# A change to a kernel

A Trainium2 kernel in raw Bass. Each change is traced through the code before it is run; then its result is given, and at the end why.

## The inputs

From the reference program:

~~~python
kernel_name = 'mk_metaformer_d1_conv_nchw256_r4_3e5cf8'
_drawn_inputs = setup_inputs
def setup_inputs(seed: int=0):
    np.random.seed(seed)
    _w = jnp.asarray
    def _rec_inputs():
        import jax
        import jax.numpy as jnp
        _gk = jax.random.key(seed)
        x = -0.0002928 + 1 * jax.random.normal(jax.random.fold_in(_gk, 1), (4, 64, 16, 16), jnp.float32)
        return x
    x = _rec_inputs()
    def _L0_conv_setup():
        import jax, jax.numpy as jnp
        import numpy as np
        B, C, H, W = (4, 64, 16, 16)
        D = 16
        key = jax.random.key(seed)
        ks = jax.random.split(key, 7)
        s_in = 1.0 / np.sqrt(C)
        return {'x': jax.random.normal(ks[0], (B, C, H, W), dtype=jnp.float32), 'wq': jax.random.uniform(ks[1], (D, C), jnp.float32, -s_in, s_in), 'bq': jax.random.uniform(ks[2], (D,), jnp.float32, -s_in, s_in), 'wk': jax.random.uniform(ks[3], (D, C), jnp.float32, -s_in, s_in), 'bk': jax.random.uniform(ks[4], (D,), jnp.float32, -s_in, s_in), 'wv': jax.random.uniform(ks[5], (C, C), jnp.float32, -s_in, s_in), 'bv': jax.random.uniform(ks[6], (C,), jnp.float32, -s_in, s_in)}
    _L0_conv_all = _L0_conv_setup()
    _L0_conv_in = {k: v for k, v in _L0_conv_all.items() if k in ('wq', 'bq', 'wk', 'bk', 'wv', 'bv')}
    del _L0_conv_all
    def _L0_ffn_setup():
        import jax, jax.numpy as jnp
        import numpy as np
        TOP_K = 2
        LN_EPS = 1e-05
        key = jax.random.key(seed)
        ks = jax.random.split(key, 8)
        B, S, D, E, H = (16, 256, 64, 8, 256)
        x = jax.random.normal(ks[0], (B, S, D), dtype=jnp.float32)
        Wr = jax.random.normal(ks[1], (D, E), dtype=jnp.float32) * 0.1
        br = jnp.zeros((E,), dtype=jnp.float32)
        ln_g = jnp.ones((E, D), dtype=jnp.float32)
        ln_b = jnp.zeros((E, D), dtype=jnp.float32)
        W1 = jax.random.normal(ks[2], (E, D, H), dtype=jnp.float32) * (1.0 / np.sqrt(D))
        b1 = jnp.zeros((E, H), dtype=jnp.float32)
        W2 = jax.random.normal(ks[3], (E, H, D), dtype=jnp.float32) * (1.0 / np.sqrt(H))
        b2 = jnp.zeros((E, D), dtype=jnp.float32)
        return {'x': x, 'Wr': Wr, 'br': br, 'ln_g': ln_g, 'ln_b': ln_b, 'W1': W1, 'b1': b1, 'W2': W2, 'b2': b2}
    _L0_ffn_all = _L0_ffn_setup()
    _L0_ffn_in = {k: v for k, v in _L0_ffn_all.items() if k in ('Wr', 'br', 'ln_g', 'ln_b', 'W1', 'b1', 'W2', 'b2')}
    del _L0_ffn_all
    return {'x': x, 'L0_conv_wq': _L0_conv_in['wq'], 'L0_conv_bq': _L0_conv_in['bq'], 'L0_conv_wk': _L0_conv_in['wk'], 'L0_conv_bk': _L0_conv_in['bk'], 'L0_conv_wv': _L0_conv_in['wv'], 'L0_conv_bv': _L0_conv_in['bv'], 'L0_ffn_Wr': _L0_ffn_in['Wr'], 'L0_ffn_br': _L0_ffn_in['br'], 'L0_ffn_ln_g': _L0_ffn_in['ln_g'], 'L0_ffn_ln_b': _L0_ffn_in['ln_b'], 'L0_ffn_W1': _L0_ffn_in['W1'], 'L0_ffn_b1': _L0_ffn_in['b1'], 'L0_ffn_W2': _L0_ffn_in['W2'], 'L0_ffn_b2': _L0_ffn_in['b2']}
def setup_inputs(seed=0):
    import zlib
    import numpy as np
    out = dict(_drawn_inputs(seed))
    spreads = {'L0_ffn_br': (0.0, 0.1),
     'L0_ffn_ln_g': (1.0, 0.2),
     'L0_ffn_ln_b': (0.0, 0.1),
     'L0_ffn_b1': (0.0, 0.1),
     'L0_ffn_b2': (0.0, 0.1)}
    factors = {}
    for name, (base, spread) in spreads.items():
        noise = np.random.default_rng([zlib.crc32(name.encode()), seed]).standard_normal(out[name].shape)
        drawn = base * np.exp(spread * noise) if base else spread * noise
        out[name] = jnp.asarray(drawn.astype(out[name].dtype))
    for name, factor in factors.items():
        out[name] = (out[name] * factor).astype(out[name].dtype)
    return out
~~~

## The kernel

This version passes the check below. Parts that the changes do not touch are left out, as marked.

~~~python
from contextlib import ExitStack
import concourse.bass as bass
from concourse import mybir
F32 = mybir.dt.float32
F16 = mybir.dt.float16
U32 = mybir.dt.uint32
ALU = mybir.AluOpType
ACT = mybir.ActivationFunctionType
AX_X = mybir.AxisListType.X
P = 128
IMAGES, C, PIX = 4, 64, 256
D = 16
E, HID = 8, 256
HALVES = 2
IMG = IMAGES // HALVES
TOK = IMG * PIX
TILES = TOK // P
PT = PIX // P
J = HID // P
UNITS = E * J
CA = C + 1
DB = 32
QK = 3 * DB
EPS_C, EPS_T = 1e-6, 1e-5
SXA = 2.0 ** 4
SWA = 2.0 ** 4
SS = (SXA * SWA) ** 2
SX = 2.0 ** 8
SW = 2.0 ** 8
SG = 1.0
WARM = 12
RING = 9
ZB, YB = 4, 4
GB = 4
A_WQ, A_WK, A_WV, A_WR, A_BV, A_BQ, A_BK, A_END = 0, QK, 2 * QK, 2 * QK + C, 2 * QK + C + E, \
    2 * QK + 2 * C + E, 2 * QK + 2 * C + E + 1, 2 * QK + 2 * C + E + 2
F_G, F_B, F_B1, F_BR, F_END = 0, E, 2 * E, 2 * E + UNITS, 3 * E + UNITS
LAG = 6
SUM_END = 12
GZ = 4
G0, G1 = 14, 26
GLAG = 1
def z_bank(g):
    return g % (ZB if g >= GZ else ZB // 2)
def sum_on_pool(s):
    return s < SUM_END
def gated_before(g):
    return max(0, (g - LAG - GLAG) // J)
def count(which, g):
    return sum(1 for i in range(g + 1) if which(i))
def build_block(nc, x, attn_w, ffn_w, w1, w2, b2, out):
    with ExitStack() as ctx:
        def sb(name, shape, dt=F32):
            return ctx.enter_context(nc.sbuf_tensor(name, shape, dt))
        def sem(name):
            return ctx.enter_context(nc.semaphore(name))
        banks = ctx.enter_context(nc.psum_tensor("banks", [P, 8, 512], F32))
        BK = [[banks[:, 4 * h + i, :] for i in range(4)] for h in range(HALVES)]
# ... lines 59 to 66 left out
        ps_F = [[BK[h][(2, 1)[i]][:, 0:PIX] for i in range(IMG)] for h in range(HALVES)]
        ps_L = [BK[h][3][:, 0:TILES * E].rearrange("p (t e) -> p t e", t=TILES) for h in range(HALVES)]
        ps_z = [BK[h][i] for h in range(HALVES) for i in (1, 2)]
        ps_y = [BK[h][i][:, 0:TILES * C].rearrange("p (t c) -> p t c", t=TILES)
                for h in range(HALVES) for i in (0, 3)]
        X = sb("X", [P, IMAGES * PT, C])
        PA = sb("PA", [P, A_END])
        PF = sb("PF", [P, F_END])
        WA = sb("WA", [P, A_BV], F16)
        gS = sb("gS", [P, E])
        b1S = sb("b1S", [P, UNITS])
        B2F = sb("B2F", [C, E, C])
        B2S = sb("B2S", [C, E, C], F16)
        ones = sb("ones", [C, P], F16)
        BA = sb("BA", [QK, 2])
        warm = sb("warm", [1, 1])
        W1F = sb("W1F", [P, E, J, P])
        W1G = sb("W1G", [P, E, J, P])
        W1S = sb("W1S", [P, E, J, P], F16)
        W2F = sb("W2F", [P, UNITS, C])
        ident = sb("ident", [P, P])
# ... lines 88 to 90 left out
        def both(name, shape, dt=F32):
            return [sb(f"{name}{h}", shape, dt) for h in range(HALVES)]
# ... lines 93 to 96 left out
        XC = both("XC", [P, TILES, C])
# ... lines 98 to 100 left out
        QS = both("QS", [QK, TOK], F16)
        KS = both("KS", [QK, TOK], F16)
        XV = both("XV", [P, TILES, C])
        VH = both("VH", [P, TILES, CA], F16)
        VL = both("VL", [P, TILES, CA], F16)
        peak = both("peak", [P, TILES])
        nmax = both("nmax", [P, TILES])
        PR = both("PR", [P, TILES, PIX])
        PTH = both("PTH", [P, IMG, PT, PIX], F16)
        PTL = both("PTL", [P, IMG, PT, PIX], F16)
        rsum = both("rsum", [P, TILES])
        T = both("T", [P, TILES, C])
# ... lines 113 to 116 left out
        TC = both("TC", [P, TILES, C])
        X2 = both("X2", [P, TILES, 2, C])
        XH = both("XH", [P, TOK], F16)
        XL = both("XL", [P, TOK], F16)
        inv2 = both("inv2", [P, TILES])
        ratio = both("ratio", [P, TILES])
        LS = both("LS", [P, TILES, E])
        LG = both("LG", [P, TILES, E])
# ... lines 125 to 130 left out
        hot = both("hot", [P, 2, TILES, E])
        gate = both("gate", [P, TILES, E])
        part = both("part", [P, 2, TILES, E])
        acc = both("acc", [P, TILES, C])
        gated = sb("gated", [P, GB, TILES, C])
        H32 = sb("H32", [P, RING, TOK])
        x_in = [sem(f"x_in{h}") for h in range(HALVES)]
        attn_in = sem("attn_in")
# ... lines 139 to 143 left out
        ident_ready = sem("ident_ready")
        half_ready = sem("half_ready")
        zeros_ready = sem("zeros_ready")
        ones_ready = sem("ones_ready")
        iota_ready = sem("iota_ready")
        vec_step = sem("vec_step")
        WA_hi = sem("WA_hi")
# ... lines 151 to 154 left out
        b2_in = sem("b2_in")
        b2_hi = sem("b2_hi")
        b2_ready = sem("b2_ready")
# ... lines 158 to 160 left out
        W1_ready = sem("W1_ready")
# ... lines 162 to 204 left out
        logits_ready = sem("logits_ready")
# ... lines 206 to 208 left out
        z_ready = sem("z_ready")
        h32_ready = sem("h32_ready")
        layer2_done = sem("layer2_done")
        y_used = sem("y_used")
        summed = sem("summed")
        block = ctx.enter_context(nc.Block())
        @block.sync
        def _(sp):
            sp.dma_start(X[:, 0:TILES, :], x[:, 0:TILES, :]).then_inc(x_in[0], 16)
            sp.dma_start(B2F[:, :, :], b2).then_inc(b2_in, 16)
            sp.dma_start(X[:, TILES:2 * TILES, :], x[:, TILES:2 * TILES, :]).then_inc(x_in[1], 16)
            sp.dma_start(PF[:, :], ffn_w).then_inc(ffn_in, 16)
            sp.dma_start(W1F[:, 0:2, :, :], w1[:, 0:2, :, :]).then_inc(w1_in[0], 16)
            sp.dma_start(PA[:, :], attn_w).then_inc(attn_in, 16)
            sp.dma_start(W1F[:, 2:E, :, :], w1[:, 2:E, :, :]).then_inc(w1_in[1], 16)
            sp.dma_start(W2F[:, :, :], w2).then_inc(w2_in, 16)
            for h in range(HALVES):
                sp.wait_ge(summed, E * (h + 1))
                sp.dma_start(out[:, TILES * h:TILES * h + TILES, :], acc[h][:, :, :]).then_inc(out_done[h], 16)
            for h in range(HALVES):
                sp.wait_ge(out_done[h], 16)
        @block.gpsimd
        def _(pool):
            nc.gpsimd.memset(zeros[:, :], 0.0).then_inc(zeros_ready, 1)
            nc.gpsimd.memset(half[:, :], -0.5).then_inc(half_ready, 1)
            nc.gpsimd.memset(ident[:, :], 0.0).then_inc(pool_step, 1)
            pool.wait_ge(pool_step, 1)
            nc.gpsimd.affine_select(out=ident[:, :], in_=ident[:, :], compare_op=ALU.not_equal, fill=1.0,
                                    base=0, pattern=[[-1, P]], channel_multiplier=1)\
                .then_inc(ident_ready, 1)
            for h in range(HALVES):
                nc.gpsimd.memset(VH[h][:, :, C:CA], SXA * SWA)
                nc.gpsimd.memset(VL[h][:, :, C:CA], 0.0)
            nc.gpsimd.memset(ones[:, :], 1.0 / SW).then_inc(ones_ready, 1)
            for h in range(HALVES):
                pool.wait_ge(var1_ready, h + 1)
                pool.wait_ge(half_ready, 1)
                nc.gpsimd.tensor_tensor(rs1[h][:, :], base1[h][:, :], half[:, :], ALU.pow)\
                    .then_inc(rs1_ready, 1)
            for e in range(E):
                last = nc.gpsimd.memset(iota[:, e:e + 1], float(e))
            last.then_inc(iota_ready, 1)
            def scale_w1(q):
                pool.wait_ge(w1_in[min(q, 1)], 16)
                pool.wait_ge(gS_ready, 1)
                es = slice(2 * q, 2 * q + 2)
                nc.gpsimd.tensor_tensor(W1G[:, es, :, :].rearrange("p e j m -> p e (j m)"),
                                        W1F[:, es, :, :].rearrange("p e j m -> p e (j m)"),
                                        gS[:, es].unsqueeze(2).broadcast_to([P, 2, HID]),
                                        ALU.mult).then_inc(W1_scaled, 1)
            def rest_w1(q, before, done):
                pool.wait_ge(W1_hi, q + 1)
                pool.wait_ge(before, done)
                es = slice(2 * q, 2 * q + 2)
                nc.gpsimd.tensor_tensor(W1S[C:P, es, :, :], W1G[C:P, es, :, :], W1S[C:P, es, :, :],
                                        ALU.subtract).then_inc(W1_ready, 1)
            def negate_peaks(h, i):
                pool.wait_ge(peak_ready, IMG * h + i + 1)
                im = slice(PT * i, PT * i + PT)
                nc.gpsimd.tensor_scalar(nmax[h][:, im], peak[h][:, im], -1.0 / SS, None, ALU.mult)\
                    .then_inc(nmax_ready, 1)
            def add_bias(h):
                nc.gpsimd.tensor_tensor(XV[h][:, :, :], X[:, TILES * h:TILES * h + TILES, :],
                                        PA[:, A_BV:A_BV + C].unsqueeze(1).broadcast_to([P, TILES, C]),
                                        ALU.add).then_inc(xv_ready, 1)
            def second_pow(h, k, done):
                pool.wait_ge(var2_ready, h + 1)
                nc.gpsimd.tensor_tensor(rs2[h][:, k, :], base2[h][:, k, :], half[:, :], ALU.pow)\
                    .then_inc(done, 1)
            def sum_y(s):
                if sum_on_pool(s):
                    h = s // E
                    pool.wait_ge(y_used, s + 1)
                    if s % E > 0:
                        pool.wait_ge(summed, s)
                    before = T[h] if s % E == 0 else acc[h]
                    nc.gpsimd.tensor_tensor(acc[h][:, :, :], before[:, :, :], gated[:, s % GB, :, :], ALU.add)\
                        .then_inc(summed, 1)
            scale_w1(0)
            negate_peaks(0, 0)
            scale_w1(1)
# ... lines 290 to 295 left out
            rest_w1(1, W1_ready, 1)
            pool.wait_ge(W1_ready, 2)
            add_bias(1)
            scale_w1(3)
            second_pow(0, 0, rs2_ready)
            second_pow(0, 1, rs2b_ready)
            second_pow(1, 0, rs2_ready)
            rest_w1(2, rs2_ready, 2)
            pool.wait_ge(W1_ready, 3)
            second_pow(1, 1, rs2b_ready)
            rest_w1(3, rs2b_ready, 2)
            pool.wait_ge(W1_ready, 4)
            for s in range(SUM_END):
                sum_y(s)
        @block.scalar
        def _(act):
            act.wait_ge(attn_in, 16)
            nc.scalar.mul(WA[:, :], PA[:, 0:A_BV], SWA).then_inc(WA_hi, 1)
            def round_x1(h, i):
                act.wait_ge(xn_ps, IMG * h + i + 1)
                nc.scalar.copy(X1H[h][:, PIX * i:PIX * i + PIX], ps_xn[h][i]).then_inc(X1H_ready, 1)
            def split_w1(q):
                act.wait_ge(W1_scaled, q + 1)
                nc.scalar.copy(W1S[:, 2 * q:2 * q + 2, :, :], W1G[:, 2 * q:2 * q + 2, :, :]).then_inc(W1_hi, 1)
            def round_b2():
                act.wait_ge(b2_in, 16)
                nc.scalar.mul(B2S[:, :, :], B2F[:, :, :], SW).then_inc(b2_hi, 1)
            def round_q(h):
                act.wait_ge(BA_ready, 1)
                act.wait_ge(q_ps, h + 1)
                nc.scalar.activation(QS[h][:, :], ps_q[h][0:QK, :], ACT.Identity, bias=BA[:, 0:1])\
                    .then_inc(q_hi, 1)
# ... lines 328 to 339 left out
            def round_probs(h, i):
                act.wait_ge(PT_ps, IMG * h + i + 1)
                nc.scalar.copy(PTH[h][:, i, :, :], ps_PT[h][i].rearrange("p (t n) -> p t n", t=PT))\
                    .then_inc(PT_hi, 1)
            def round_values(h):
                act.wait_ge(V_ps, h + 1)
                nc.scalar.copy(VH[h][:, :, 0:C], ps_V[h]).then_inc(V_hi, 1)
            def gelu_table():
                nc.scalar.activation(warm[:, :], half[0:1, 0:1], ACT.Gelu)
            def round_x(h, i):
                act.wait_ge(F_ps, IMG * h + i + 1)
                nc.scalar.copy(XH[h][:, PIX * i:PIX * i + PIX], ps_F[h][i]).then_inc(XH_ready, 1)
            def tanh(h):
                act.wait_ge(gap_ready, h + 1)
                nc.scalar.activation(th[h][:, :], gap[h][:, :], ACT.Tanh, scale=0.5).then_inc(th_ready, 1)
            def gelu(g):
                u, r = g % UNITS, g % RING
                if g == 0:
                    act.wait_ge(b1_ready, 2)
                act.wait_ge(z_ready, g + 1)
                if g >= RING:
                    act.wait_ge(layer2_done, g - RING + 1)
                nc.scalar.activation(H32[:, r, :], ps_z[z_bank(g)], ACT.Gelu, bias=b1S[:, u:u + 1],
                                     scale=1.0 / (SX * SW)).then_inc(h32_ready, 1)
# ... lines 364 to 392 left out
            gelu(1)
            gelu(2)
            gelu(3)
            gelu(4)
            gelu(5)
            tanh(0)
            gelu(6)
            gelu(7)
            gelu(8)
            gelu(9)
            tanh(1)
            gelu(10)
            gelu(11)
            gelu(12)
            gelu(13)
            for g in range(G0, HALVES * UNITS):
                gelu(g)
        @block.vector
        def _(dve):
            chain = [0]
            def step(ins):
                chain[0] += 1
                ins.then_inc(vec_step, 1)
                dve.wait_ge(vec_step, chain[0])
            def center(out, src, m2):
                return nc.vector.tensor_tensor(out[:, :, :], src, m2[:, :, 0:1].broadcast_to([P, TILES, C]),
                                        ALU.subtract)
# ... lines 420 to 425 left out
            def first_stats(h):
                dve.wait_ge(x_in[h], 16)
                for t in range(TILES):
                    last = nc.vector.bn_stats(st[h][:, t, :], X[:, TILES * h + t, :])
                last.then_inc(st_ready, 1)
            def first_moments(h):
                dve.wait_ge(st_ready, h + 1)
                for t in range(TILES):
                    last = nc.vector.bn_aggr(mv[h][:, t, :], st[h][:, t, :])
                last.then_inc(mv_ready, 1)
            def first_variance(h):
                dve.wait_ge(mv_ready, h + 1)
                nc.vector.tensor_scalar(base1[h][:, :], mv[h][:, :, 1], EPS_C, SXA ** -2, ALU.add, ALU.mult)\
                    .then_inc(var1_ready, 1)
            def first_center(h):
                dve.wait_ge(mv_ready, h + 1)
                center(XC[h], X[:, TILES * h:TILES * h + TILES, :], mv[h]).then_inc(xc_ready, 1)
            def first_norm(h, i):
                dve.wait_ge(xc_ready, h + 1)
                dve.wait_ge(rs1_ready, h + 1)
                scale_twice(X1[h], XC[h], rs1[h], i).then_inc(x1_ready, 1)
# ... lines 447 to 453 left out
            def scale_gains():
                dve.wait_ge(ffn_in, 16)
                nc.vector.tensor_scalar(gS[:, :], PF[:, F_G:F_G + E], SW, None, ALU.mult)\
                    .then_inc(gS_ready, 1)
# ... lines 458 to 461 left out
                    .then_inc(X1L_ready, 1)
            def rest_b2():
                dve.wait_ge(b2_hi, 1)
                nc.vector.scalar_tensor_tensor(out=B2S[DB:C, :, :], in0=B2F[DB:C, :, :], scalar=SW,
                                               in1=B2S[DB:C, :, :], op0=ALU.mult, op1=ALU.subtract)\
                    .then_inc(b2_ready, 1)
            def rest_q(h):
                dve.wait_ge(BA_ready, 1)
                dve.wait_ge(q_hi, h + 1)
                nc.vector.scalar_tensor_tensor(out=QS[h][DB:2 * DB, :], in0=ps_q[h][DB:2 * DB, :],
                                               scalar=BA[DB:2 * DB, 0:1], in1=QS[h][DB:2 * DB, :],
                                               op0=ALU.add, op1=ALU.subtract).then_inc(q_ready, 1)
# ... lines 474 to 483 left out
            def peaks(h, i):
                dve.wait_ge(S_ps, IMG * h + i + 1)
                nc.vector.tensor_reduce(peak[h][:, PT * i:PT * i + PT], ps_S[h][i], AX_X, ALU.max)\
                    .then_inc(peak_ready, 1)
            def rest_values(h):
                dve.wait_ge(V_hi, h + 1)
                nc.vector.tensor_tensor(VL[h][:, :, 0:C], ps_V[h], VH[h][:, :, 0:C], ALU.subtract)\
                    .then_inc(V_ready, 1)
            def rest_probs(h, i):
                dve.wait_ge(PT_hi, IMG * h + i + 1)
                nc.vector.tensor_tensor(PTL[h][:, i, :, :], ps_PT[h][i].rearrange("p (t n) -> p t n", t=PT),
                                        PTH[h][:, i, :, :], ALU.subtract).then_inc(PT_ready, 1)
            def invert_sums(h):
                dve.wait_ge(O_ps, h + 1)
                nc.vector.reciprocal(rsum[h][:, :], ps_O[h][:, :, C]).then_inc(sums_ready, 1)
# ... lines 499 to 532 left out
            def route(h, stage):
                if stage == 0:
                    dve.wait_ge(rs2b_ready, h + 1)
                    step(nc.vector.reciprocal(inv2[h][:, :], rs2[h][:, 0, :]))
                    step(nc.vector.scalar_tensor_tensor(out=ratio[h][:, :], in0=rs2[h][:, 1, :],
                                                        scalar=1.0 / SWA, in1=inv2[h][:, :],
                                                        op0=ALU.mult, op1=ALU.mult))
                    dve.wait_ge(L_ps, h + 1)
                    step(nc.vector.tensor_tensor(LS[h][:, :, :], ps_L[h],
                                                 ratio[h][:, :].unsqueeze(2).broadcast_to([P, TILES, E]),
                                                 ALU.mult))
                    nc.vector.tensor_tensor(LG[h][:, :, :], LS[h][:, :, :],
                                            PF[:, F_BR:F_BR + E].unsqueeze(1).broadcast_to([P, TILES, E]),
                                            ALU.add).then_inc(logits_ready, 1)
                elif stage == 1:
                    dve.wait_ge(logits_ready, h + 1)
                    for t in range(TILES):
                        last = nc.vector.max(top[h][:, t, :], LG[h][:, t, :])
                    last.then_inc(top_ready, 1)
                elif stage == 2:
                    dve.wait_ge(top_ready, h + 1)
                    nc.vector.tensor_tensor(gap[h][:, :], top[h][:, :, 0], top[h][:, :, 1], ALU.subtract)\
                        .then_inc(gap_ready, 1)
                    for t in range(TILES):
                        last = nc.vector.max_index(topi[h][:, t, :], top[h][:, t, :], LG[h][:, t, :])
                    step(last)
                    nc.vector.tensor_copy(topf[h][:, :, :], topi[h][:, :, 0:2]).then_inc(topf_ready, 1)
                elif stage == 3:
                    dve.wait_ge(iota_ready, 1)
                    dve.wait_ge(topf_ready, h + 1)
                    for k in range(2):
                        nc.vector.tensor_tensor(hot[h][:, k, :, :],
                                                iota[:, :].unsqueeze(1).broadcast_to([P, TILES, E]),
                                                topf[h][:, :, k:k + 1].broadcast_to([P, TILES, E]),
                                                ALU.is_equal)
                    dve.wait_ge(th_ready, h + 1)
                    for k in range(2):
                        last = nc.vector.tensor_scalar(wab[h][:, k, :], th[h][:, :], (0.5 - k) * SG, 0.5 * SG,
                                                       ALU.mult, ALU.add)
                    last.then_inc(wab_ready, 1)
                elif stage == 4:
                    dve.wait_ge(wab_ready, h + 1)
                    for k in range(2):
                        last = nc.vector.tensor_tensor(part[h][:, k, :, :], hot[h][:, k, :, :],
                                                       wab[h][:, k, :].unsqueeze(2)
                                                       .broadcast_to([P, TILES, E]), ALU.mult)
                    step(last)
                    nc.vector.tensor_tensor(gate[h][:, :, :], part[h][:, 0, :, :], part[h][:, 1, :, :],
                                            ALU.add).then_inc(gate_ready, 1)
            def gate_y(s):
                h, e = s // E, s % E
                dve.wait_ge(layer2_done, J * (s + 1))
                if e == 0:
                    dve.wait_ge(gate_ready, h + 1)
                if s >= GB:
                    dve.wait_ge(summed, s - GB + 1)
                nc.vector.tensor_tensor(gated[:, s % GB, :, :], ps_y[s % YB],
                                        gate[h][:, :, e:e + 1].broadcast_to([P, TILES, C]), ALU.mult)\
                    .then_inc(y_used, 1)
            def sum_y(s):
                if not sum_on_pool(s):
                    h = s // E
                    dve.wait_ge(y_used, s + 1)
                    dve.wait_ge(summed, s)
                    nc.vector.tensor_tensor(acc[h][:, :, :], acc[h][:, :, :], gated[:, s % GB, :, :], ALU.add)\
                        .then_inc(summed, 1)
            first_stats(0)
            first_moments(0)
            first_variance(0)
# ... lines 602 to 653 left out
            route(0, 2)
            route(0, 3)
            route(0, 4)
            gate_y(0)
            gate_y(1)
            route(1, 0)
            route(1, 1)
            gate_y(2)
            route(1, 2)
            route(1, 3)
            gate_y(3)
            route(1, 4)
            for s in range(4, SUM_END):
                gate_y(s)
            for s in range(SUM_END, HALVES * E):
                gate_y(s)
                sum_y(s)
        @block.tensor
        def _(pe):
            def keep_warm(bank, n):
                for _ in range(n):
                    nc.tensor.matmul(bank, zeros[:, 0:P], zeros[:, :], start=True, stop=True)
# ... lines 676 to 678 left out
            def turn_x1(h, i):
                pe.wait_ge(x1_ready, IMG * h + i + 1)
                for t in range(PT):
                    last = nc.tensor.transpose(ps_xn[h][i][:, P * t:P * t + P],
                                               X1[h][:, PT * i + t, :, :].rearrange("p k c -> p (k c)"),
                                               ident[:, :])
                last.then_inc(xn_ps, 1)
# ... lines 686 to 734 left out
                                                   ident[:, :])
                last.then_inc(PT_ps, 1)
            def attend(h, i):
                pe.wait_ge(ones_ready, 1)
                pe.wait_ge(V_ready, h + 1)
                pe.wait_ge(PT_ready, IMG * h + i + 1)
                for t in range(PT):
                    k = PT * i + t
                    for m in range(PT):
                        ph = PTH[h][:, i, m, P * t:P * t + P]
                        pl = PTL[h][:, i, m, P * t:P * t + P]
                        vh, vl = VH[h][:, PT * i + m, :], VL[h][:, PT * i + m, :]
                        nc.tensor.matmul(ps_O[h][:, k, 0:CA], ph, vh, start=(m == 0), stop=False)
                        nc.tensor.matmul(ps_O[h][:, k, 0:CA], ph, vl, start=False, stop=False)
                        last = nc.tensor.matmul(ps_O[h][:, k, 0:CA], pl, vh, start=False, stop=(m == PT - 1))
                if i == IMG - 1:
                    last.then_inc(O_ps, 1)
# ... lines 752 to 759 left out
            def logits(h):
                pe.wait_ge(XL_ready, IMG * (h + 1))
                for t in range(TILES):
                    ts = slice(P * t, P * t + P)
                    last = two_parts(ps_L[h][:, t, :], WA[:, A_WR:A_WR + E], XH[h][:, ts], XL[h][:, ts])
                last.then_inc(L_ps, 1)
            def layer1(g):
                h, e, j = g // UNITS, (g % UNITS) // J, g % J
                pe.wait_ge(W1_ready, e // 2 + 1)
                if g in (0, GZ + 2):
                    pe.wait_ge(XL_ready, IMG if g == 0 else 2 * IMG)
                before = [n for n in range(g) if z_bank(n) == z_bank(g)]
                if before:
                    pe.wait_ge(h32_ready, before[-1] + 1)
                nc.tensor.matmul(ps_z[z_bank(g)], W1S[:, e, j, :], XH[h][:, :], start=True, stop=False)
                nc.tensor.matmul(ps_z[z_bank(g)], W1S[:, e, j, :], XL[h][:, :], start=False, stop=True)\
                    .then_inc(z_ready, 1)
            def layer2(g):
                u, j, s = g % UNITS, g % J, g // J
                if j == 0 and s >= YB:
                    pe.wait_ge(y_used, s - YB + 1)
                if j == 0 and s < YB and s % 2 == 1:
                    pe.wait_ge(logits_ready, s // 2 + 1)
                if g == 0:
                    pe.wait_ge(w2_in, 16)
                    pe.wait_ge(b2_ready, 1)
                if j == 0:
                    nc.tensor.matmul(ps_y[s % YB], ones[:, :],
                                     B2S[:, u // J, :].unsqueeze(1).broadcast_to([C, TILES, C]),
                                     start=True, stop=False, skip_group_check=True)
                pe.wait_ge(h32_ready, g + 1)
                for t in range(TILES):
                    last = nc.tensor.matmul(ps_y[s % YB][:, t, :], H32[:, g % RING, P * t:P * t + P], W2F[:, u, :],
                                            start=False, stop=(j == J - 1), skip_group_check=True)
                last.then_inc(layer2_done, 1)
            turn_x1(0, 0)
            turn_x1(0, 1)
            turn_x1(1, 0)
# ... lines 798 to 833 left out
            logits(0)
            layer1(2)
            layer1(3)
            layer1(4)
            layer1(5)
            layer1(6)
            layer2(0)
            logits(1)
            layer1(7)
            layer2(1)
            layer2(2)
            layer1(8)
            layer1(9)
            layer1(10)
            layer2(3)
            layer2(4)
            layer1(11)
            layer1(12)
            layer1(13)
            layer2(5)
            layer2(6)
            layer2(7)
            for g in range(G0, G1):
                layer1(g)
                layer2(g - LAG)
            layer1(26)
            layer1(27)
            layer2(20)
            layer1(28)
            layer2(21)
            layer1(29)
            layer1(30)
            layer2(22)
            layer1(31)
            layer2(23)
            layer2(24)
            layer2(25)
            layer2(26)
            layer2(27)
            layer2(28)
            layer2(29)
            layer2(30)
            layer2(31)
_OUTS = [((P, IMAGES * PT, C), 'float32')]
def laid_out(x, L0_conv_wq, L0_conv_bq, L0_conv_wk, L0_conv_bk, L0_conv_wv, L0_conv_bv, L0_ffn_Wr,
             L0_ffn_br, L0_ffn_ln_g, L0_ffn_ln_b, L0_ffn_W1, L0_ffn_b1, L0_ffn_W2, L0_ffn_b2):
    import numpy as np
    tokens = x.reshape(IMAGES, C, PT, P).transpose(3, 0, 2, 1).reshape(P, IMAGES * PT, C)
    a = np.zeros((P, A_END), np.float32)
    f = np.zeros((P, F_END), np.float32)
    for top in (0, C):
        rows = slice(top, top + C)
        for b in range(3):
            a[rows, A_WQ + DB * b:A_WQ + DB * b + D] = L0_conv_wq.T
            a[rows, A_WK + DB * b:A_WK + DB * b + D] = L0_conv_wk.T
        a[rows, A_WV:A_WV + C] = L0_conv_wv.T
        a[rows, A_WR:A_WR + E] = L0_ffn_Wr
        f[rows, F_G:F_G + E] = L0_ffn_ln_g.T
    f[0:C, F_B:F_B + E] = L0_ffn_ln_b.T
    for b in range(3):
        a[DB * b:DB * b + D, A_BQ] = L0_conv_bq
        a[DB * b:DB * b + D, A_BK] = L0_conv_bk
    a[:, A_BV:A_BV + C] = L0_conv_bv
    f[:, F_B1:F_B1 + UNITS] = L0_ffn_b1.reshape(UNITS, P).T
    f[:, F_BR:F_BR + E] = L0_ffn_br
    b2 = np.zeros((C, E, C), np.float32)
    b2[0] = b2[DB] = L0_ffn_b2
    w1 = L0_ffn_W1.transpose(1, 0, 2).reshape(1, C, E, J, P)
    w1 = np.concatenate([w1, w1]).reshape(P, E, J, P)
    w2 = L0_ffn_W2.reshape(UNITS, P, C).transpose(1, 0, 2)
    return {"x": tokens, "attn_w": a, "ffn_w": f, "w1": w1, "w2": w2, "b2": b2}
def kernel(**inputs):
# ... lines 906 to 911 left out
    for name, a in laid_out(**{k: _np.asarray(v) for k, v in inputs.items()}).items():
        a = _np.ascontiguousarray(a)
        arrays[f"in_{name}_dram"] = a
        args.append(nc.dram_tensor(f"in_{name}_dram", a.shape, _mybir.dt.from_np(a.dtype), kind="ExternalInput").ap())
    for i, (shape, dtype) in enumerate(_OUTS):
        dt = _mybir.dt.from_np(_np.dtype(dtype))
        args.append(nc.dram_tensor(f"out_{i}_dram", shape, dt, kind="ExternalOutput").ap())
# ... lines 919 to 923 left out
~~~

## The check

Each version is built for the chip and then run in the instruction-level simulator with its race detector on. The run must end, and the outputs must be finite and agree with the reference within bounds. A version can fail by a data race, a semaphore race, a deadlock, NaN or inf, wrong values, a read of memory that it has not written, or a refusal by the build. The simulator fills memory that was never written with NaN and refuses most reads of bytes that still belong to an earlier tile.

## Change 1, to the kernel above

~~~diff
--- before.py
+++ after.py
@@ -27,27 +27,20 @@
 SS = (SXA * SWA) ** 2
 SX = 2.0 ** 8
 SW = 2.0 ** 8
-SG = 1.0
+SG = 2.0 ** 10
+SB = 2.0 ** 8
+KG = 2 * E
 WARM = 12
-RING = 9
-ZB, YB = 4, 4
-GB = 4
+RING = 14
+ZB = 4
 A_WQ, A_WK, A_WV, A_WR, A_BV, A_BQ, A_BK, A_END = 0, QK, 2 * QK, 2 * QK + C, 2 * QK + C + E, \
     2 * QK + 2 * C + E, 2 * QK + 2 * C + E + 1, 2 * QK + 2 * C + E + 2
 F_G, F_B, F_B1, F_BR, F_END = 0, E, 2 * E, 2 * E + UNITS, 3 * E + UNITS
-LAG = 6
-SUM_END = 12
 GZ = 4
-G0, G1 = 14, 26
-GLAG = 1
+def g_bank(s):
+    return s % HALVES if s > 3 else 0
 def z_bank(g):
     return g % (ZB if g >= GZ else ZB // 2)
-def sum_on_pool(s):
-    return s < SUM_END
-def gated_before(g):
-    return max(0, (g - LAG - GLAG) // J)
-def count(which, g):
-    return sum(1 for i in range(g + 1) if which(i))
 def build_block(nc, x, attn_w, ffn_w, w1, w2, b2, out):
     with ExitStack() as ctx:
         def sb(name, shape, dt=F32):
@@ -67,17 +60,21 @@
         ps_F = [[BK[h][(2, 1)[i]][:, 0:PIX] for i in range(IMG)] for h in range(HALVES)]
         ps_L = [BK[h][3][:, 0:TILES * E].rearrange("p (t e) -> p t e", t=TILES) for h in range(HALVES)]
         ps_z = [BK[h][i] for h in range(HALVES) for i in (1, 2)]
-        ps_y = [BK[h][i][:, 0:TILES * C].rearrange("p (t c) -> p t c", t=TILES)
-                for h in range(HALVES) for i in (0, 3)]
+        ps_y = [BK[h][0] for h in range(HALVES)]
+        ps_G = [BK[h][3] for h in range(HALVES)]
+        ps_bias = [BK[1][0][:, PIX * h:PIX * h + PIX].rearrange("p (t c) -> p t c", t=TILES) for h in range(HALVES)]
+        ps_out = [BK[h][3][:, 0:TILES * C].rearrange("p (t c) -> p t c", t=TILES) for h in range(HALVES)]
         X = sb("X", [P, IMAGES * PT, C])
         PA = sb("PA", [P, A_END])
         PF = sb("PF", [P, F_END])
         WA = sb("WA", [P, A_BV], F16)
         gS = sb("gS", [P, E])
         b1S = sb("b1S", [P, UNITS])
-        B2F = sb("B2F", [C, E, C])
-        B2S = sb("B2S", [C, E, C], F16)
-        ones = sb("ones", [C, P], F16)
+        B2F = sb("B2F", [KG, C])
+        B2S = sb("B2S", [P, 2, C], F16)
+        identh = sb("identh", [P, P], F16)
+        fold = sb("fold", [P, C])
+        sel = sb("sel", [P, E, P], F16)
         BA = sb("BA", [QK, 2])
         warm = sb("warm", [1, 1])
         W1F = sb("W1F", [P, E, J, P])
@@ -131,8 +128,10 @@
         hot = both("hot", [P, 2, TILES, E])
         gate = both("gate", [P, TILES, E])
         part = both("part", [P, 2, TILES, E])
+        gcut = both("gcut", [P, TILES, P], F16)
+        gateT = both("gateT", [P, TOK], F16)
+        YS = both("YS", [P, TOK])
         acc = both("acc", [P, TILES, C])
-        gated = sb("gated", [P, GB, TILES, C])
         H32 = sb("H32", [P, RING, TOK])
         x_in = [sem(f"x_in{h}") for h in range(HALVES)]
         attn_in = sem("attn_in")
@@ -144,7 +143,11 @@
         ident_ready = sem("ident_ready")
         half_ready = sem("half_ready")
         zeros_ready = sem("zeros_ready")
-        ones_ready = sem("ones_ready")
+        identh_ready = sem("identh_ready")
+        fold_ready = sem("fold_ready")
+        sel_step = sem("sel_step")
+        sel_ready = sem("sel_ready")
+        cleared = sem("cleared")
         iota_ready = sem("iota_ready")
         vec_step = sem("vec_step")
         WA_hi = sem("WA_hi")
@@ -209,13 +212,23 @@
         z_ready = sem("z_ready")
         h32_ready = sem("h32_ready")
         layer2_done = sem("layer2_done")
-        y_used = sem("y_used")
-        summed = sem("summed")
+        gcut_hi = sem("gcut_hi")
+        gcut_ready = sem("gcut_ready")
+        gateT_ps = sem("gateT_ps")
+        gateT_ready = sem("gateT_ready")
+        bias_ps = sem("bias_ps")
+        bias_ready = sem("bias_ready")
+        G_ps = sem("G_ps")
+        hg_ready = sem("hg_ready")
+        ys_ready = sem("ys_ready")
+        out_ps = sem("out_ps")
+        acc_ready = sem("acc_ready")
         block = ctx.enter_context(nc.Block())
         @block.sync
         def _(sp):
             sp.dma_start(X[:, 0:TILES, :], x[:, 0:TILES, :]).then_inc(x_in[0], 16)
-            sp.dma_start(B2F[:, :, :], b2).then_inc(b2_in, 16)
+            for k in range(2):
+                sp.dma_start(B2F[E * k:E * k + E, :], b2[0, :, :]).then_inc(b2_in, 16)
             sp.dma_start(X[:, TILES:2 * TILES, :], x[:, TILES:2 * TILES, :]).then_inc(x_in[1], 16)
             sp.dma_start(PF[:, :], ffn_w).then_inc(ffn_in, 16)
             sp.dma_start(W1F[:, 0:2, :, :], w1[:, 0:2, :, :]).then_inc(w1_in[0], 16)
@@ -223,7 +236,7 @@
             sp.dma_start(W1F[:, 2:E, :, :], w1[:, 2:E, :, :]).then_inc(w1_in[1], 16)
             sp.dma_start(W2F[:, :, :], w2).then_inc(w2_in, 16)
             for h in range(HALVES):
-                sp.wait_ge(summed, E * (h + 1))
+                sp.wait_ge(acc_ready, h + 1)
                 sp.dma_start(out[:, TILES * h:TILES * h + TILES, :], acc[h][:, :, :]).then_inc(out_done[h], 16)
             for h in range(HALVES):
                 sp.wait_ge(out_done[h], 16)
@@ -239,7 +252,9 @@
             for h in range(HALVES):
                 nc.gpsimd.memset(VH[h][:, :, C:CA], SXA * SWA)
                 nc.gpsimd.memset(VL[h][:, :, C:CA], 0.0)
-            nc.gpsimd.memset(ones[:, :], 1.0 / SW).then_inc(ones_ready, 1)
+            nc.gpsimd.memset(B2S[:, :, :], 0.0).then_inc(cleared, 1)
+            for h in range(HALVES):
+                nc.gpsimd.memset(gcut[h][:, :, :], 0.0).then_inc(cleared, 1)
             for h in range(HALVES):
                 pool.wait_ge(var1_ready, h + 1)
                 pool.wait_ge(half_ready, 1)
@@ -248,6 +263,17 @@
             for e in range(E):
                 last = nc.gpsimd.memset(iota[:, e:e + 1], float(e))
             last.then_inc(iota_ready, 1)
+            pool.wait_ge(ident_ready, 1)
+            nc.gpsimd.tensor_copy(identh[:, :], ident[:, :]).then_inc(identh_ready, 1)
+            nc.gpsimd.tensor_tensor(fold[:, :], ident[:, 0:C], ident[:, C:P], ALU.add).then_inc(fold_ready, 1)
+            def select_rows():
+                nc.gpsimd.memset(sel[:, :, :], 0.0).then_inc(sel_step, 1)
+                for k in range(2):
+                    pool.wait_ge(sel_step, k + 1)
+                    last = nc.gpsimd.affine_select(out=sel[:, :, :], in_=sel[:, :, :], compare_op=ALU.not_equal,
+                                                   fill=1.0 / SG, base=-E * k, pattern=[[-1, E], [0, P]],
+                                                   channel_multiplier=1)
+                    last.then_inc(sel_step if k == 0 else sel_ready, 1)
             def scale_w1(q):
                 pool.wait_ge(w1_in[min(q, 1)], 16)
                 pool.wait_ge(gS_ready, 1)
@@ -275,15 +301,6 @@
                 pool.wait_ge(var2_ready, h + 1)
                 nc.gpsimd.tensor_tensor(rs2[h][:, k, :], base2[h][:, k, :], half[:, :], ALU.pow)\
                     .then_inc(done, 1)
-            def sum_y(s):
-                if sum_on_pool(s):
-                    h = s // E
-                    pool.wait_ge(y_used, s + 1)
-                    if s % E > 0:
-                        pool.wait_ge(summed, s)
-                    before = T[h] if s % E == 0 else acc[h]
-                    nc.gpsimd.tensor_tensor(acc[h][:, :, :], before[:, :, :], gated[:, s % GB, :, :], ALU.add)\
-                        .then_inc(summed, 1)
             scale_w1(0)
             negate_peaks(0, 0)
             scale_w1(1)
@@ -297,6 +314,7 @@
             pool.wait_ge(W1_ready, 2)
             add_bias(1)
             scale_w1(3)
+            select_rows()
             second_pow(0, 0, rs2_ready)
             second_pow(0, 1, rs2b_ready)
             second_pow(1, 0, rs2_ready)
@@ -304,9 +322,6 @@
             pool.wait_ge(W1_ready, 3)
             second_pow(1, 1, rs2b_ready)
             rest_w1(3, rs2b_ready, 2)
-            pool.wait_ge(W1_ready, 4)
-            for s in range(SUM_END):
-                sum_y(s)
         @block.scalar
         def _(act):
             act.wait_ge(attn_in, 16)
@@ -318,8 +333,9 @@
                 act.wait_ge(W1_scaled, q + 1)
                 nc.scalar.copy(W1S[:, 2 * q:2 * q + 2, :, :], W1G[:, 2 * q:2 * q + 2, :, :]).then_inc(W1_hi, 1)
             def round_b2():
-                act.wait_ge(b2_in, 16)
-                nc.scalar.mul(B2S[:, :, :], B2F[:, :, :], SW).then_inc(b2_hi, 1)
+                act.wait_ge(b2_in, 32)
+                act.wait_ge(cleared, 1)
+                nc.scalar.mul(B2S[0:KG, 0, :], B2F[:, :], SB).then_inc(b2_hi, 1)
             def round_q(h):
                 act.wait_ge(BA_ready, 1)
                 act.wait_ge(q_ps, h + 1)
@@ -352,6 +368,12 @@
             def tanh(h):
                 act.wait_ge(gap_ready, h + 1)
                 nc.scalar.activation(th[h][:, :], gap[h][:, :], ACT.Tanh, scale=0.5).then_inc(th_ready, 1)
+            def turn_gates(h):
+                act.wait_ge(gateT_ps, h + 1)
+                nc.scalar.copy(gateT[h][:, :], ps_G[h]).then_inc(gateT_ready, 1)
+            def copy_y(h):
+                act.wait_ge(layer2_done, UNITS * (h + 1))
+                nc.scalar.copy(YS[h][:, :], ps_y[h]).then_inc(ys_ready, 1)
             def gelu(g):
                 u, r = g % UNITS, g % RING
                 if g == 0:
@@ -393,20 +415,23 @@
             gelu(1)
             gelu(2)
             gelu(3)
+            tanh(0)
             gelu(4)
             gelu(5)
-            tanh(0)
             gelu(6)
+            turn_gates(0)
             gelu(7)
             gelu(8)
+            tanh(1)
             gelu(9)
-            tanh(1)
             gelu(10)
-            gelu(11)
-            gelu(12)
-            gelu(13)
-            for g in range(G0, HALVES * UNITS):
+            turn_gates(1)
+            for g in range(11, UNITS + 4):
                 gelu(g)
+            copy_y(0)
+            for g in range(UNITS + 4, HALVES * UNITS):
+                gelu(g)
+            copy_y(1)
         @block.vector
         def _(dve):
             chain = [0]
@@ -462,9 +487,8 @@
                     .then_inc(X1L_ready, 1)
             def rest_b2():
                 dve.wait_ge(b2_hi, 1)
-                nc.vector.scalar_tensor_tensor(out=B2S[DB:C, :, :], in0=B2F[DB:C, :, :], scalar=SW,
-                                               in1=B2S[DB:C, :, :], op0=ALU.mult, op1=ALU.subtract)\
-                    .then_inc(b2_ready, 1)
+                nc.vector.scalar_tensor_tensor(out=B2S[0:KG, 1, :], in0=B2F[:, :], scalar=SB, in1=B2S[0:KG, 0, :],
+                                               op0=ALU.mult, op1=ALU.subtract).then_inc(b2_ready, 1)
             def rest_q(h):
                 dve.wait_ge(BA_ready, 1)
                 dve.wait_ge(q_hi, h + 1)
@@ -579,23 +603,27 @@
                     step(last)
                     nc.vector.tensor_tensor(gate[h][:, :, :], part[h][:, 0, :, :], part[h][:, 1, :, :],
                                             ALU.add).then_inc(gate_ready, 1)
-            def gate_y(s):
-                h, e = s // E, s % E
-                dve.wait_ge(layer2_done, J * (s + 1))
-                if e == 0:
                     dve.wait_ge(gate_ready, h + 1)
-                if s >= GB:
-                    dve.wait_ge(summed, s - GB + 1)
-                nc.vector.tensor_tensor(gated[:, s % GB, :, :], ps_y[s % YB],
-                                        gate[h][:, :, e:e + 1].broadcast_to([P, TILES, C]), ALU.mult)\
-                    .then_inc(y_used, 1)
-            def sum_y(s):
-                if not sum_on_pool(s):
-                    h = s // E
-                    dve.wait_ge(y_used, s + 1)
-                    dve.wait_ge(summed, s)
-                    nc.vector.tensor_tensor(acc[h][:, :, :], acc[h][:, :, :], gated[:, s % GB, :, :], ALU.add)\
-                        .then_inc(summed, 1)
+                    dve.wait_ge(cleared, h + 2)
+                    nc.vector.tensor_copy(gcut[h][:, :, 0:E], gate[h][:, :, :]).then_inc(gcut_hi, 1)
+                    dve.wait_ge(gcut_hi, h + 1)
+                    nc.vector.tensor_tensor(gcut[h][:, :, E:KG], gate[h][:, :, :], gcut[h][:, :, 0:E],
+                                            ALU.subtract).then_inc(gcut_ready, 1)
+            def add_bias(h):
+                dve.wait_ge(bias_ps, h + 1)
+                nc.vector.scalar_tensor_tensor(out=T[h][:, :, :], in0=ps_bias[h], scalar=1.0 / (SG * SB),
+                                               in1=T[h][:, :, :], op0=ALU.mult, op1=ALU.add)\
+                    .then_inc(bias_ready, 1)
+            def weigh(s):
+                for g in range(J * s, J * s + J):
+                    dve.wait_ge(h32_ready, g + 1)
+                    dve.wait_ge(G_ps, s + 1)
+                    nc.vector.tensor_tensor(H32[:, g % RING, :], ps_G[g_bank(s)], H32[:, g % RING, :], ALU.mult)\
+                        .then_inc(hg_ready, 1)
+            def finish(h):
+                dve.wait_ge(out_ps, h + 1)
+                dve.wait_ge(bias_ready, h + 1)
+                nc.vector.tensor_tensor(acc[h][:, :, :], ps_out[h], T[h][:, :, :], ALU.add).then_inc(acc_ready, 1)
             first_stats(0)
             first_moments(0)
             first_variance(0)
@@ -654,20 +682,23 @@
             route(0, 2)
             route(0, 3)
             route(0, 4)
-            gate_y(0)
-            gate_y(1)
             route(1, 0)
             route(1, 1)
-            gate_y(2)
+            weigh(0)
             route(1, 2)
+            weigh(1)
             route(1, 3)
-            gate_y(3)
             route(1, 4)
-            for s in range(4, SUM_END):
-                gate_y(s)
-            for s in range(SUM_END, HALVES * E):
-                gate_y(s)
-                sum_y(s)
+            weigh(2)
+            add_bias(0)
+            weigh(3)
+            add_bias(1)
+            for s in range(4, E + 2):
+                weigh(s)
+            finish(0)
+            for s in range(E + 2, HALVES * E):
+                weigh(s)
+            finish(1)
         @block.tensor
         def _(pe):
             def keep_warm(bank, n):
@@ -735,7 +766,6 @@
                                                    ident[:, :])
                 last.then_inc(PT_ps, 1)
             def attend(h, i):
-                pe.wait_ge(ones_ready, 1)
                 pe.wait_ge(V_ready, h + 1)
                 pe.wait_ge(PT_ready, IMG * h + i + 1)
                 for t in range(PT):
@@ -774,24 +804,54 @@
                 nc.tensor.matmul(ps_z[z_bank(g)], W1S[:, e, j, :], XH[h][:, :], start=True, stop=False)
                 nc.tensor.matmul(ps_z[z_bank(g)], W1S[:, e, j, :], XL[h][:, :], start=False, stop=True)\
                     .then_inc(z_ready, 1)
-            def layer2(g):
-                u, j, s = g % UNITS, g % J, g // J
-                if j == 0 and s >= YB:
-                    pe.wait_ge(y_used, s - YB + 1)
-                if j == 0 and s < YB and s % 2 == 1:
-                    pe.wait_ge(logits_ready, s // 2 + 1)
-                if g == 0:
+            def turn_gates(h):
+                pe.wait_ge(identh_ready, 1)
+                pe.wait_ge(gcut_ready, h + 1)
+                for t in range(TILES):
+                    last = nc.tensor.matmul(ps_G[h][:, P * t:P * t + P], gcut[h][:, t, :], identh[:, :],
+                                            start=True, stop=True)
+                last.then_inc(gateT_ps, 1)
+            def biases(h):
+                pe.wait_ge(b2_ready, 1)
+                pe.wait_ge(gateT_ready, h + 1)
+                for t in range(TILES):
+                    for k in range(2):
+                        last = nc.tensor.matmul(ps_bias[h][:, t, :], gateT[h][:, P * t:P * t + P], B2S[:, k, :],
+                                                start=(k == 0), stop=(k == 1))
+                last.then_inc(bias_ps, 1)
+            def spread(s):
+                h, e = s // E, s % E
+                if s == 0:
+                    pe.wait_ge(sel_ready, 1)
+                pe.wait_ge(gateT_ready, h + 1)
+                before = [n for n in range(s) if g_bank(n) == g_bank(s)]
+                if before:
+                    pe.wait_ge(hg_ready, J * (before[-1] + 1))
+                if g_bank(s) == 1 and g_bank(s - 2) == 0:
+                    pe.wait_ge(gateT_ready, 2)
+                if s == E + 2:
+                    pe.wait_ge(acc_ready, 1)
+                nc.tensor.matmul(ps_G[g_bank(s)], sel[:, e, :], gateT[h][:, :], start=True, stop=True)\
+                    .then_inc(G_ps, 1)
+            def layer2(s):
+                h, e = s // E, s % E
+                if s == 0:
                     pe.wait_ge(w2_in, 16)
-                    pe.wait_ge(b2_ready, 1)
-                if j == 0:
-                    nc.tensor.matmul(ps_y[s % YB], ones[:, :],
-                                     B2S[:, u // J, :].unsqueeze(1).broadcast_to([C, TILES, C]),
-                                     start=True, stop=False, skip_group_check=True)
-                pe.wait_ge(h32_ready, g + 1)
+                if s == E:
+                    pe.wait_ge(bias_ready, 2)
+                for j in range(J):
+                    g = J * s + j
+                    pe.wait_ge(hg_ready, g + 1)
+                    nc.tensor.matmul(ps_y[h][C * j:C * j + C, :], W2F[:, J * e + j, :], H32[:, g % RING, :],
+                                     start=(e == 0), stop=(e == E - 1)).then_inc(layer2_done, 1)
+            def fold_y(h):
+                pe.wait_ge(fold_ready, 1)
+                pe.wait_ge(ys_ready, h + 1)
+                pe.wait_ge(hg_ready, J * (E + 1) if h == 0 else J * HALVES * E)
                 for t in range(TILES):
-                    last = nc.tensor.matmul(ps_y[s % YB][:, t, :], H32[:, g % RING, P * t:P * t + P], W2F[:, u, :],
-                                            start=False, stop=(j == J - 1), skip_group_check=True)
-                last.then_inc(layer2_done, 1)
+                    last = nc.tensor.matmul(ps_out[h][:, t, :], YS[h][:, P * t:P * t + P], fold[:, :],
+                                            start=True, stop=True)
+                last.then_inc(out_ps, 1)
             turn_x1(0, 0)
             turn_x1(0, 1)
             turn_x1(1, 0)
@@ -834,46 +894,39 @@
             logits(0)
             layer1(2)
             layer1(3)
+            logits(1)
             layer1(4)
             layer1(5)
+            turn_gates(0)
             layer1(6)
-            layer2(0)
-            logits(1)
             layer1(7)
-            layer2(1)
-            layer2(2)
+            spread(0)
             layer1(8)
             layer1(9)
+            spread(1)
+            turn_gates(1)
+            layer2(0)
             layer1(10)
-            layer2(3)
-            layer2(4)
+            spread(2)
             layer1(11)
-            layer1(12)
-            layer1(13)
-            layer2(5)
-            layer2(6)
-            layer2(7)
-            for g in range(G0, G1):
-                layer1(g)
-                layer2(g - LAG)
-            layer1(26)
-            layer1(27)
-            layer2(20)
-            layer1(28)
-            layer2(21)
-            layer1(29)
-            layer1(30)
-            layer2(22)
-            layer1(31)
-            layer2(23)
-            layer2(24)
-            layer2(25)
-            layer2(26)
-            layer2(27)
-            layer2(28)
-            layer2(29)
-            layer2(30)
-            layer2(31)
+            biases(0)
+            layer2(1)
+            biases(1)
+            for s in range(6, HALVES * E + 1):
+                spread(s - 3)
+                if s < HALVES * E:
+                    layer1(J * s)
+                layer2(s - 4)
+                if s < HALVES * E:
+                    layer1(J * s + 1)
+                if s == E + 4:
+                    fold_y(0)
+            spread(HALVES * E - 2)
+            layer2(HALVES * E - 3)
+            spread(HALVES * E - 1)
+            layer2(HALVES * E - 2)
+            layer2(HALVES * E - 1)
+            fold_y(1)
 _OUTS = [((P, IMAGES * PT, C), 'float32')]
 def laid_out(x, L0_conv_wq, L0_conv_bq, L0_conv_wk, L0_conv_bk, L0_conv_wv, L0_conv_bv, L0_ffn_Wr,
              L0_ffn_br, L0_ffn_ln_g, L0_ffn_ln_b, L0_ffn_W1, L0_ffn_b1, L0_ffn_W2, L0_ffn_b2):
~~~

### Trace

1. The hunks in diff order.
 - Constants: `SG` 1024, `SB` 256, `KG` 16, `RING` 14; `g_bank` is new and the LAG family is dropped.
 - PSUM: `ps_y` is bank 0 of each half, `ps_G` and `ps_out` are bank 3, and `ps_bias` is two column halves of `BK[1][0]`.
 - SBUF: `B2F` and `B2S` are reshaped; `identh`, `fold`, `sel`, `gcut`, `gateT` and `YS` are added; `ones` and `gated` go.
 - Semaphores: `ones_ready`, `y_used` and `summed` go; `cleared`, `sel_step`, `sel_ready`, `hg_ready`, `G_ps` and others come.
 - sync: two loads of `b2[0]`, and the output waits on `acc_ready`.
 - Pool: clears, `identh`, `fold`, `select_rows`; `sum_y` goes.
 - Scalar: `round_b2`, `turn_gates`, `copy_y` and a new order. Vector: `rest_b2`, gate split, `add_bias`, `weigh`, `finish`.
 - Tensor: the `ones_ready` wait goes; `turn_gates`, `biases`, `spread`, `layer2` and `fold_y` have a new order.

2. b2 load. `b2[0, :, :]` is [8, 64], and `laid_out` fills `b2[0]` with the biases. The two DMAs fill rows 0-7 and 8-15 and add 32 together; `act.wait_ge(b2_in, 32)` needs both. Pool clears `B2S`, `cleared` reaches 1, scalar writes rows 0-15 of plane 0, and vector writes plane 1 after `b2_hi`. PE reads all 128 rows, with rows 16-127 zero. All of it is written before `b2_ready`.

3. Does removing `pe.wait_ge(ones_ready, 1)` expose the `VH`/`VL` column memsets? Those Pool memsets precede the pow that raises `rs1_ready`. `first_norm` waits on that and raises `x1_ready`, and `turn_x1` waits on `x1_ready`. PE therefore inherits an order after a Pool instruction later than the memsets, the same kind of coverage that the `ones` memset gave.

4. Values.
 - `sel` keeps zero except where p - e - 8k = 0, so rows e and e+8 hold 2^-10.
 - `gcut` columns 0-7 are the fp16 high part and 8-15 the rest; the others are cleared (`cleared >= h+2`, Pool's order of increments).
 - Multiplying by `identh` transposes. `spread` gives (hi + lo)/1024, the gate, on every partition.
 - Biases carry SG*SB = 2^18, and `add_bias` divides by it.
 - `fold` has a one at p = c and p = 64+c, adding the two j halves of `YS`. The arithmetic agrees.

5. Operand rules. `weigh` has one PSUM input and writes SBUF. Pool touches no PSUM. `ps_y[h][64:128, :]` starts at partition 64 with 64 columns of weights. Its `start` at e = 0 clears only quadrants 2-3; the Trainium skill's PSUM page puts the zero region at bank by written quadrants, so the j = 0 group in quadrants 0-1 keeps its bits. SBUF growth is about 14 KB on printed buffers far below the limit.

6. G banks. s = 0..3 use bank 0, then 4:0, 5:1, 6:0. `spread(1)` waits `hg_ready` 2, `spread(4)` waits 8, `spread(5)` waits `gateT_ready` 2, `spread(8)` waits 14. `fold_y(0)` waits `hg_ready` 18, so weigh(8) has read bank 0 before `ps_out[0]` is written. `spread(10)` waits `acc_ready` 1, after `finish(0)`. `fold_y(1)` waits 32. Each reuse has its reader behind it.

7. Ring and cycles, first trips.
 - `tanh(0)` follows gelu(3), which needs only layer1(3).
 - `turn_gates(0)` on PE then gets `gcut_ready` 1; the scalar copy follows gelu(6), fed by layer1(6), ahead of `spread(0)`.
 - `spread(1)` needs weigh(0), which follows route(1,1), fed by logits(1).
 - `turn_gates(1)` needs route(1,4), thus `tanh(1)` after gelu(8), and layer1(8) is already issued.

 logits(1) waits on `XL_ready` 4, whose `rest_x` producers are in omitted lines; none stands in the printed tails.

8. Middle and last. gelu(14) waits `layer2_done` 1 and gelu(19) waits 6. `copy_y(0)` needs 16, given by layer2(7) at loop s = 11. layer1(23) in that trip needs gelu(19), issued before the copy; layer1(24) needs gelu(20), issued after it, and layer2(7) is ahead on PE. `fold_y(0)` at s = 12 needs `ys_ready` 1 and weigh(8). Vector reaches `finish(0)` after weigh(9), whose `spread(9)` opened trip 12. The tail runs spread 13, 14, 15 and layer2 12 to 15. No cycle.

9. Bank `BK[1][0]`. `ps_bias[0]` is columns 0-255 and `ps_bias[1]` is columns 256-511 of one 2 KiB bank. PE issues `biases(0)`, `layer2(1)`, `biases(1)`. Vector runs `weigh(2)`, `add_bias(0)`, `weigh(3)`, `add_bias(1)`. What keeps `biases(1)` from writing while `add_bias(0)` reads?

10. The waits of `biases(1)` are `b2_ready` 1 and `gateT_ready` 2. The latter comes from route(1,4), which stands before weigh(2) in vector's program. `layer2(1)` in between waits `hg_ready` up to 4, raised by weigh(1). Neither reaches `add_bias(0)`, which comes after the sixth `hg_ready` increment. The first PE wait that covers it would be `bias_ready` 2 at `layer2(8)`, or `hg_ready` 7 from weigh(3), both after `biases(1)`.

11. The reverse direction: `add_bias(0)` waits `bias_ps` 1, met by `biases(0)` alone. So PE writes columns 256-511 over all four quadrants while vector may read columns 0-255 of the same bank and quadrants. The Trainium skill's PSUM page says different engines on one bank and quadrant collide even at disjoint columns, and asks for a guard by bank. The bytes are disjoint, so no value is overwritten; the fault is the unordered bank access. A rough schedule could separate the two in time, since layer2(1) holds two fp32 matmuls, but no semaphore does.

12. The other shared banks. `layer2(8)` waits `bias_ready` 2 before entering `BK[1][0]`. `copy_y(0)` reads `BK[0][0]` while PE writes `BK[1][0]`. `turn_gates(h)` into bank 3 waits `gcut_ready`, after the `LS` read of the logits. These are covered.

13. Weighing: values, ring slots and progress hold on the printed lines. The one open place is `biases(1)` against `add_bias(0)` in `BK[1][0]`, a conflict if ordering is judged per bank. It would pass only if disjoint columns, or separation in time, were accepted. The forecast is a PSUM bank conflict reported as a race.

Verdict before the run: it fails with a data race (chance of passing: 39 in 100).

### Result

The version failed with a data race.

~~~text
PsumBankConflict: PSUM bank conflict (core 0): DVE READ(banks) and the earlier PE WRITE(banks) both use PSUM bank 4, partitions 0-31, and nothing orders them: the earlier instruction is PE instruction #226 and engine DVE is only synchronized with PE instructions through #216.
Prior Instruction I-994 :  PE Matmult out=[dt.float32@banks_set+2496:[[4096, 128], [1, 64]]] in=[dt.float16@B2S_set+64:[[128, 128], [1, 64]], dt.float16@gateT1_set+384:[[512, 128], [1, 128]]] start_tensor_calc=False stop_tensor_calc=True tile_size=(128, 128) tile_position=(0, 0)  update:S[bias_ps]++1
Current Instruction I-568 : DVE TensorScalarPtr wait:S[bias_ps]>=1 out=[dt.float32@T0_set:[[256, 128], [1, 256]]] in=[dt.float32@banks_set+2048:[[4096, 128], [1, 256]], 0.000003814697265625, dt.float32@T0_set:[[256, 128], [1, 256]]] op0=AluOpType.mult reverse0=False op1=AluOpType.add reverse1=False apply_transpose=False is_tensor_scalar_addr=False is_scalar_tensor_tensor=True is_tensor_tensor_scan=False negate_second_output=False  update:S[bias_ready]++1
~~~

## Trying a fix

Steps 9 to 11 found it: bank 4 is `BK[1][0]`. PE #226, at offset 2496 with `gateT1`, is the last matmul of `biases(1)`; I-568 is `add_bias(0)`, whose `bias_ps>=1` covers PE only through #216. PE must wait for `bias_ready` 1.

~~~diff
--- before.py
+++ after.py
@@ -815,4 +815,6 @@
                 pe.wait_ge(b2_ready, 1)
                 pe.wait_ge(gateT_ready, h + 1)
+                if h > 0:
+                    pe.wait_ge(bias_ready, h)
                 for t in range(TILES):
                     for k in range(2):
~~~

`biases(1)` now starts after `add_bias(0)` has read the bank, and `add_bias(1)` already waits for `bias_ps` 2. The new wait should not deadlock: `weigh(2)` needs `spread(2)` and `layer1(5)`, `route(1, 4)` needs `tanh(1)` after `gelu(8)`, and all their PE work precedes `biases(1)`. Later bank reuses have waits. The remaining risk is a fault or a wrong value that the stop hid, perhaps resting on an omitted line. Chance of passing: 85 in 100.

The patched version passed the check.

The run confirms that `pe.wait_ge(bias_ready, 1)` orders the bank accesses and that the simulator's outputs agree; the patched version was not run on a chip. The patch cures the fault and keeps the whole change. It gives up any overlap of `biases(1)`, and of the PE work queued behind it, with `add_bias(0)`. Making `add_bias(0)` wait for `bias_ps` 2 would be another place to mend (not run).

## Why change 1 failed

The deciding rule is in the message and in the Trainium skill's PSUM page: two engines on one bank and quadrant must be ordered. The page measures read against write there as a hardware error with wrong reads, so a run on the chip could end with that error and wrong biases whenever the two overlap. Before the change this bank was `ps_y[2]`: `gate_y` waited for `layer2_done`, and its next writer waited for `y_used`.

The trace in hindsight. The forecast of the trace was right, by the real cause. Steps 9 to 11 decided it.

Step 10 has one false detail: after `biases(1)`, the first covering PE wait is not "`hg_ready` 7 from weigh(3)". `spread(4)` comes earlier on PE, in trip s = 7, and waits `hg_ready` 8. The conclusion stands, since that is still after `biases(1)`.

The result settles step 13's doubt: for two engines in PSUM, the checker judges by bank and partitions, not by bytes. Step 7 rested `XL_ready` on left-out lines. The patched version, with the same ring, folds and order of calls, agrees with steps 2 to 8 in the simulator.

To carry over. When a change packs two PSUM results into column halves of one bank, check that the second TensorE write and the other engine's read of the first half are ordered, one way or the other, wherever they share a quadrant, because a wait on the bytes alone leaves the bank unguarded.
